# A change to a kernel

A Trainium2 kernel in raw Bass. Each change is traced through the code before it is run; then its result is given, and at the end why.

## The inputs

From the reference program:

~~~python
kernel_name = 'mk_gnn_preln_d1_gnn_r64_9ec9bb'
~~~

The reference program's inputs, by name, type and shape:

~~~text
x: float32 [10000, 512]
src: int32 [5000]
dst: int32 [5000]
L0_gnn_Wp0: float32 [512, 512]
L0_gnn_bp0: float32 [512]
L0_gnn_Wl0: float32 [512, 512]
L0_gnn_bl0: float32 [512]
L0_gnn_Wr0: float32 [512, 512]
L0_gnn_g0: float32 [512]
L0_gnn_be0: float32 [512]
L0_gnn_Wp1: float32 [512, 512]
L0_gnn_bp1: float32 [512]
L0_gnn_Wl1: float32 [512, 512]
L0_gnn_bl1: float32 [512]
L0_gnn_Wr1: float32 [512, 512]
L0_gnn_g1: float32 [512]
L0_gnn_be1: float32 [512]
L0_gnn_Wp2: float32 [512, 512]
L0_gnn_bp2: float32 [512]
L0_gnn_Wl2: float32 [512, 512]
L0_gnn_bl2: float32 [512]
L0_gnn_Wr2: float32 [512, 512]
~~~

## The kernel

This version passes the check below. Parts that the changes do not touch are left out, as marked.

~~~python
from contextlib import ExitStack
import concourse.bass as bass
from concourse import mybir
P = 128
ALU = mybir.AluOpType
ACT = mybir.ActivationFunctionType
F32 = mybir.dt.float32
F32R = mybir.dt.float32r
BF16 = mybir.dt.bfloat16
I32 = mybir.dt.int32
EPS = 1e-5
LAYERS = 3
CONSTS = 12
DMA = 16
RANK_RING = 4
RANK_BANKS = 2
CHUNK = 4
CHUNKS = 2
EDGE_RING = 4
EDGE_BANKS = 2
NODE_RING = 4
NODE_STEPS_BESIDE = {-3: (-4,), -2: (-3,), -1: (-2, -1)}
NODE_STEPS_BESIDE_PE = {-1: (-2, -1), 0: (0,)}
def write_out(count, ring, body):
    return lambda i: body(i // ring, i % ring, lambda d: 0 <= i + d < count)
def sweep(eng, count, ring, low, high, body, begin=None, beside=None):
    first, end = 1 - low // ring, (count - high) // ring
    step = write_out(count, ring, body)
    for i in range(-high if begin is None else begin, first * ring):
        step(i)
    with eng.Fori(first, end) as j:
        for s in range(ring):
            body(j, s, lambda d: True)
    for i in range(end * ring, count - low):
        step(i)
        if beside:
            beside(i)
def sage_kernel(nc, x_in, src_in, dst_in, weights, out):
    N, D = x_in.shape
    E = src_in.shape[0]
    K = D // P
    NODE_TILES = -(-N // P)
    LAST_ROWS = N - (NODE_TILES - 1) * P
    EDGE_TILES = -(-E // P)
    EDGES = EDGE_TILES * P
    EDGE_ROWS = E // EDGE_TILES
    PAD_NODE = NODE_TILES * P
    BIAS_ROW = EDGES
    HALF = EDGES // 2
    STEP = CHUNK * CHUNKS
    STEPS = EDGE_TILES // STEP
    assert EDGE_TILES % STEP == 0
    assert D == 512 and EDGE_ROWS * EDGE_TILES == E and EDGE_ROWS <= P and NODE_TILES < P and HALF < 4096
    with ExitStack() as ctx:
        def sb(name, shape, dt):
            return ctx.enter_context(nc.sbuf_tensor(name, shape, dt))
        def sem(name):
            return ctx.enter_context(nc.semaphore(name))
        def sems(name, n):
            return [sem(f"{name}{i}") for i in range(n)]
        node_x = nc.dram_tensor("node_x", [NODE_TILES * P, D], F32).ap()
        edge_table = nc.dram_tensor("edge_table", [EDGES + 1, D], F32).ap()
        bank = [ctx.enter_context(nc.psum_tensor(f"bank{i}", [P, 512], F32)) for i in range(8)]
# ... lines 64 to 114 left out
        owner = sb("owner", [P, P], I32)
        gathered = sb("gathered", [P, EDGE_RING, D], F32)
        gather_idx = sb("gather_idx", [P, EDGE_RING], I32)
        same = sb("same", [P, EDGE_RING, P], F32R)
        carries = sb("carries", [P, EDGE_RING, P], F32)
        h_pre = sb("h_pre", [P, D], F32)
        h_high = sb("h_high", [P, D], F32R)
        h_low = sb("h_low", [P, D], F32R)
        agg = sb("agg", [P, EDGE_RING, K, P], F32)
        agg_high = sb("agg_high", [P, K, P], F32R)
        agg_low = sb("agg_low", [P, K, P], F32R)
        edge_out = sb("edge_out", [P, EDGE_RING, D], F32)
        xt_high = sb("xt_high", [P, NODE_RING, K, P], F32R)
        xt_low = sb("xt_low", [P, NODE_RING, K, P], F32R)
# ... lines 129 to 133 left out
        def carve(buf, shapes):
            flat, at, views = buf[:].rearrange(buf_axes[len(buf[:].shape)]), 0, []
            for ring, width, dt in shapes:
                words = ring * width // (2 if dt == BF16 else 1)
                view = flat[:, at:at + words].bitcast(dt)
                views.append(view.rearrange("p (s c) -> p s c", s=ring))
                at += words
            assert at <= EDGE_RING * D
            return views
# ... lines 143 to 157 left out
        in_rstd = sb("in_rstd", [P, NODE_RING], F32)
# ... lines 159 to 202 left out
        e_idx = sem("e_idx")
        e_gathered = sems("e_gathered", EDGE_RING)
        e_turned = sem("e_turned")
        e_xt_high = sem("e_xt_high")
# ... lines 207 to 218 left out
        e_out = sem("e_out")
        e_stored = sems("e_stored", EDGE_RING)
        n_loaded = sems("n_loaded", NODE_RING)
        n_residual = sems("n_residual", NODE_RING)
        n_idx = sem("n_idx")
        n_gathered = sems("n_gathered", NODE_RING)
        n_turned = sem("n_turned")
        n_xt_high = sem("n_xt_high")
        n_xt_low = sem("n_xt_low")
        n_product = sem("n_product")
        n_summed = sem("n_summed")
        n_relu = sem("n_relu")
        n_stats = sem("n_stats")
        n_mean = sem("n_mean")
        n_std = sem("n_std")
        n_rstd = sem("n_rstd")
        n_off = sem("n_off")
        n_out = sem("n_out")
        n_stored = sems("n_stored", NODE_RING)
        in_s_stats = sem("in_s_stats")
        in_s_mean = sem("in_s_mean")
        in_s_std = sem("in_s_std")
        in_s_rstd = sem("in_s_rstd")
        in_s_off = sem("in_s_off")
        in_s_done = sem("in_s_done")
        def reach(eng, s, value):
            if not isinstance(value, int) or value > 0:
                eng.wait_ge(s, value)
        class Phase:
            def __init__(self, l, count, ring):
                self.l, self.count, self.ring = l, count, ring
            def at(self, j, s, d):
                return j * self.ring + (s + d), (s + d) % self.ring, j + (s + d) // self.ring
            def tiles(self, t):
                return t + (self.l * self.count + 1)
            def slot(self, slot, turn):
                per_layer = -(-(self.count - slot) // self.ring)
                return turn * DMA + (self.l * per_layer + 1) * DMA
        def over_tiles(row, count=CHUNK):
            return row.rearrange("p (t c) -> p t c", t=1).to_broadcast([P, count, row.shape[1]])
        def over_columns(values, columns=P):
            return values.rearrange("p (t c) -> p t c", c=1).to_broadcast([P, values.shape[1], columns])
        def edges(l):
            return Phase(l, EDGE_TILES, EDGE_RING)
        def nodes(l):
            return Phase(l, NODE_TILES, NODE_RING)
        def all_edge_rows_stored(eng, l):
            for s in range(EDGE_RING):
                eng.wait_ge(e_stored[s], DMA * (l + 1) * (-(-(EDGE_TILES - s) // EDGE_RING)))
        def all_nodes_stored(eng, l):
            for s in range(NODE_RING):
                eng.wait_ge(n_stored[s], DMA * (l + 1) * (-(-(NODE_TILES - s) // NODE_RING)))
        block = ctx.enter_context(nc.Block())
        @block.sync
        def _(sp):
            def load_weights(l, ms):
                for m in ms:
                    if l:
                        sp.wait_ge(w_low_done[m], K * l)
                        sp.wait_ge(w_high_done[m], K * l)
                        if l > 1 and m == "p":
                            sp.wait_ge(bias_product["p"], l - 1)
                        if l > 1 and m == "r":
                            sp.wait_ge(bias_product["l"], l - 1)
                    sp.dma_start(stage[m][:], weights[l]["W" + m].rearrange("(k p) n -> p k n", p=P)
                                 ).then_inc(w_loaded[m], DMA)
            def load_biases(l):
                for m in "pl":
                    if l:
                        sp.wait_ge(bias_done[m], l)
                    sp.dma_start(bias_stage[m][:], weights[l]["b" + m].rearrange("(a n) -> a n", a=1)
                                 .to_broadcast([P, D])).then_inc(bias_loaded[m], DMA)
            def load_affine(l):
                if l > 1:
                    sp.wait_ge(w_low_done["r"], K * l)
                    sp.wait_ge(w_high_done["r"], K * l)
                    sp.wait_ge(w_low_done["p"], K * l)
                    sp.wait_ge(shift_done, l - 1)
                for buf, name in ((gain, "g"), (shift, "be")):
                    sp.dma_start(buf[:], weights[l][name]).then_inc(affine_loaded, DMA)
# ... lines 299 to 301 left out
            sp.dma_start(src_i[0:EDGE_ROWS, :], src_in.rearrange("(p t) -> p t", t=EDGE_TILES)
                         ).then_inc(graph_loaded, DMA)
            load_weights(0, "plr")
            load_biases(0)
            for l in range(LAYERS):
                if l + 1 < LAYERS:
                    load_affine(l + 1)
                    load_weights(l + 1, "pl")
                sp.wait_ge(bias_done["l"], l + 1)
                sp.dma_start(edge_table[BIAS_ROW:BIAS_ROW + 1, :], bias["l"][0:1, :]
                             ).then_inc(bias_stored, DMA)
                ph = nodes(l)
                source = x_in if l == 0 else node_x
                target = out if l == LAYERS - 1 else node_x
                def load_nodes(t, slot):
                    rows = P if not isinstance(t, int) or t < NODE_TILES - 1 or l else LAST_ROWS
                    sp.dma_start(x_tile[0:rows, slot, :], source[bass.ds(t * P, rows), :]
                                 ).then_inc(n_loaded[slot], DMA)
                if l:
                    all_nodes_stored(sp, l - 1)
                    sp.wait_ge(n_turned, NODE_TILES * l)
                else:
                    sp.wait_ge(rows_cleared, 2)
                for t in range(NODE_RING):
                    load_nodes(t, t)
                ph = edges(l)
                def store_edges(j, s, alive):
                    t, slot, turn = ph.at(j, s, 0)
                    sp.wait_ge(e_out, ph.tiles(t))
                    sp.dma_start(edge_table[bass.ds(t * P, P), :], edge_out[:, slot, :]
                                 ).then_inc(e_stored[slot], DMA)
                sweep(sp, EDGE_TILES, EDGE_RING, 0, 0, store_edges)
                if l + 1 < LAYERS:
                    load_biases(l + 1)
                    load_weights(l + 1, "r")
                ph = nodes(l)
                def move_nodes(j, s, alive):
                    if alive(5) and j * NODE_RING + s + 5 >= NODE_RING if isinstance(j, int) else True:
                        t, slot, turn = ph.at(j, s, 5)
                        sp.wait_ge(n_turned, ph.tiles(t - NODE_RING))
                        load_nodes(t, slot)
                    if alive(-2):
                        t, slot, turn = ph.at(j, s, -2)
                        last = isinstance(t, int) and t == NODE_TILES - 1 and l == LAYERS - 1
                        rows = LAST_ROWS if last else P
                        sp.wait_ge(n_out, ph.tiles(t))
                        sp.dma_start(target[bass.ds(t * P, rows), :], y[0:rows, slot, :]
                                     ).then_inc(n_stored[slot], DMA)
                    if l == LAYERS - 1 and alive(3):
                        t, slot, turn = ph.at(j, s, 3)
                        rows = P if not isinstance(t, int) or t < NODE_TILES - 1 else LAST_ROWS
                        if not isinstance(t, int) or t >= NODE_RING:
                            sp.wait_ge(n_out, ph.tiles(t - NODE_RING))
                        sp.dma_start(residual[0:rows, slot, :], x_in[bass.ds(t * P, rows), :]
                                     ).then_inc(n_residual[slot], DMA)
                sweep(sp, NODE_TILES, NODE_RING, -2, 5, move_nodes)
            all_nodes_stored(sp, LAYERS - 1)
        @block.gpsimd
        def _(pool):
            def triangle(buf, compare, sign=1):
                nc.gpsimd.affine_select(out=buf[:], in_=ones[:], compare_op=compare, fill=0.0, base=0,
                                        pattern=[[sign, P]], channel_multiplier=-sign).then_inc(consts, 1)
            nc.gpsimd.memset(dst_i[:], PAD_NODE).then_inc(pads_done, 1)
            nc.gpsimd.memset(src_i[:], 0).then_inc(pads_done, 1)
            nc.gpsimd.memset(ones[:], 1.0).then_inc(memset_done, 1)
# ... lines 367 to 371 left out
            nc.gpsimd.iota(column_no[:], pattern=[[1, P]], base=0, channel_multiplier=0,
                           allow_small_or_imprecise_dtypes=True).then_inc(consts, 1)
            nc.gpsimd.iota(partition_no[:], pattern=[[1, 1]], base=0, channel_multiplier=1,
                           allow_small_or_imprecise_dtypes=True).then_inc(consts, 1)
            nc.gpsimd.memset(eps[:], EPS).then_inc(consts, 1)
            nc.gpsimd.memset(ones_b[:], 1.0).then_inc(consts, 1)
# ... lines 378 to 386 left out
            def diagonals(j, c, first):
                chunk, slots = j * CHUNKS + c, slice(c * CHUNK, (c + 1) * CHUNK)
                tiles = bass.ds(chunk * CHUNK, CHUNK)
                if not first:
                    pool.wait_ge(row_done, (chunk - (CHUNKS - 1)) * CHUNK)
                for diag, digit in ((diag_hi, hi_f), (diag_lo, lo_f)):
                    last = nc.gpsimd.tensor_tensor(diag[:, slots, :], over_tiles(ident_b[:]),
                                                   over_columns(digit[:, tiles]), ALU.mult)
                last.then_inc(diag_done, 1)
            def low_halves(m):
                for k in range(K):
                    pool.wait_ge(w_high_done[m], k + 1)
                    nc.gpsimd.tensor_tensor(w_low[m][:, k, :], stage[m][:, k, :], w_high[m][:, k, :].bitcast(F32),
                                            ALU.subtract).then_inc(w_low_done[m], 1)
            for c in range(CHUNKS):
                diagonals(0, c, True)
            low_halves("p")
            low_halves("l")
# ... lines 405 to 409 left out
            nc.gpsimd.memset(residual[:], 0.0).then_inc(rows_cleared, 1)
            def indexed(count, ring, ahead, low, copy, issue, also=None):
                def step(j, s, alive):
                    def tile(d):
                        return j + (s + d) // ring, (s + d) % ring, j * ring + (s + d)
                    if alive(ahead + 1) or alive(ahead):
                        copy(*tile(ahead + 1), alive(ahead + 1), alive(ahead))
                    if alive(ahead):
                        issue(*tile(ahead))
                    if also:
                        also(j, s, alive)
                sweep(pool, count, ring, low, ahead + 1, step)
            pool.wait_ge(sorted_ready, 1)
            for l in range(LAYERS):
                ph = edges(l)
                if l:
                    all_nodes_stored(pool, l - 1)
                def copy_index(ph, idx_copied, gathers, freed, idx_buf, table):
                    def copy(j, s, t, exists, before):
                        if before:
                            pool.wait_ge(idx_copied, ph.tiles(t - 1))
                            reach(pool, freed, ph.tiles(t - 1 - ph.ring))
                        if exists:
                            reach(pool, gathers[s], ph.slot(s, j - 1))
                            nc.gpsimd.tensor_copy(idx_buf[:, s:s + 1], table[:, bass.ds(t, 1)]
                                                  ).then_inc(idx_copied, 1)
                    return copy
                def add_bias(j, s, alive):
                    if alive(-2):
                        t, slot, turn = edges(l).at(j, s, -2)
                        pool.wait_ge(e_scaled, edges(l).tiles(t))
                        nc.gpsimd.tensor_tensor(edge_out[:, slot, :], edge_out[:, slot, :], bias["l"][:], ALU.add
                                                ).then_inc(e_out, 1)
                def gather_sources(j, s, t):
                    nc.gpsimd.indirect_dma_start(
                        out=gathered[:, s, :], out_offset=None, in_=x_in if l == 0 else node_x,
                        in_offset=bass.IndirectOffsetOnAxis(ap=gather_idx[:, s:s + 1], axis=0)
                    ).then_inc(e_gathered[s], DMA)
                pool.wait_ge(bias_done["l"], l + 1)
                indexed(EDGE_TILES, EDGE_RING, 4 if l == 0 else 3, -2,
                        copy_index(ph, e_idx, e_gathered, e_turned, gather_idx, sorted_src), gather_sources,
                        add_bias)
# ... lines 452 to 456 left out
                def gather_edge_rows(j, s, t):
                    nc.gpsimd.indirect_dma_start(
                        out=edge_row[:, s, :], out_offset=None, in_=edge_table,
                        in_offset=bass.IndirectOffsetOnAxis(ap=owner_idx[:, s:s + 1], axis=0)
                    ).then_inc(n_gathered[s], DMA)
# ... lines 462 to 464 left out
        def _(pe):
            def split_product(psum, a_high, a_low, m):
                for k in range(K):
                    nc.tensor.matmul(psum, a_low[:, k, :], w_high[m][:, k, :], start=(k == 0), stop=False)
                    nc.tensor.matmul(psum, a_high[:, k, :], w_low[m][:, k, :], start=False, stop=False)
                    last = nc.tensor.matmul(psum, a_high[:, k, :], w_high[m][:, k, :],
                                            start=False, stop=(k == K - 1))
                return last
            def shift_product(m, of, l):
                pe.wait_ge(shift_done, l)
                pe.wait_ge(w_loaded[of], DMA * (l + 1))
                if l > 1:
                    pe.wait_ge(bias_done[m], l)
                for k in range(K):
                    last = nc.tensor.matmul(bank[6 if m == "p" else 7][:], shift_cols[:, k, :],
                                            stage[of][:, k, :], start=(k == 0), stop=(k == K - 1))
                last.then_inc(bias_product[m], 1)
            pe.wait_ge(consts, CONSTS)
            def count_chunk(chunk, first, last):
                pe.wait_ge(hot_done, chunk + 1)
                for i in range(CHUNK):
                    t = bass.ds(chunk * CHUNK + i, 1)
                    hot_hi, hot_lo = (hot[:, a, t, :].rearrange("p t c -> p (t c)") for a in range(2))
                    start, stop = first and i == 0, last and i == CHUNK - 1
                    nc.tensor.matmul(bank[0][:, 0:P], hot_lo, hot_hi, start=start, stop=stop, skip_group_check=True)
                    done = nc.tensor.matmul(bank[1][:, 0:P], hot_hi, hot_lo, start=start, stop=stop,
                                            skip_group_check=True)
                done.then_inc(counted, 1)
# ... lines 493 to 508 left out
            nc.tensor.matmul(bank[5][:, 0:P], ident[:], start[:], start=True, stop=False,
                             skip_group_check=True).then_inc(table_added, 1)
            def rank_step(j, s, alive):
                if alive(1):
# ... lines 513 to 518 left out
                    hot_hi = hot[:, 0, bass.ds(t, 1), :].rearrange("p t c -> p (t c)")
                    nc.tensor.matmul(row[:, 0:P], ones_b[:], diag_lo[:, slot, :], start=True, stop=False)
                    nc.tensor.matmul(row[:, 0:P], digit_b[:], diag_hi[:, slot, :], start=False, stop=True)
                    nc.tensor.matmul(bank[6 + slot % RANK_BANKS][:, 0:P], hot_hi, ident_b[:], start=True, stop=True
                                     ).then_inc(row_done, 1)
                if alive(0):
# ... lines 525 to 527 left out
                    nc.tensor.matmul(bank[5][:, 0:P], hot_hi, hot_lo, start=False,
                                     stop=False, skip_group_check=True).then_inc(table_added, 1)
                    pe.wait_ge(hot_t_done, t + 1)
                    reach(pe, rank_read, t - 1)
                    nc.tensor.matmul(bank[2 + slot % RANK_BANKS][:, 0:2 * P], hot_t[:, slot, :],
                                     lookup[:, slot, :], start=True, stop=True
                                     ).then_inc(looked_up, 1)
            sweep(pe, EDGE_TILES, STEP, 0, 1, rank_step)
            def sort_chunk(j, c, first, last):
                pe.wait_ge(placed_done, j * CHUNKS + (c + 1))
                for i in range(CHUNK):
                    slot = c * CHUNK + i
                    done = nc.tensor.matmul(bank[4][:, 0:3 * EDGE_TILES], place[:, slot, :], placed[:, slot, :],
                                            start=first and i == 0, stop=last and i == CHUNK - 1,
                                            skip_group_check=True)
                done.then_inc(sorted_chunk, 1)
            for c in range(CHUNKS):
# ... lines 545 to 550 left out
            for l in range(LAYERS):
                ph = edges(l)
                if l:
                    pe.wait_ge(n_summed, NODE_TILES * l)
                    shift_product("p", "p", l)
                    shift_product("l", "r", l)
                for m in "pl":
                    pe.wait_ge(w_low_done[m], K * (l + 1))
                def sum_bank(slot):
                    return bank[4 if l == 0 else 4 + slot % EDGE_BANKS]
                def edge_step(j, s, alive):
                    if alive(1):
                        t, slot, turn = ph.at(j, s, 1)
                        if l == 0:
                            pe.wait_ge(in_s_done, t + 1)
                        else:
                            pe.wait_ge(e_gathered[slot], ph.slot(slot, turn))
                        reach(pe, e_xt_low, ph.tiles(t - EDGE_BANKS))
# ... lines 569 to 577 left out
                    if alive(-1):
                        t, slot, turn = ph.at(j, s, -1)
                        pe.wait_ge(e_masks, ph.tiles(t))
                        pe.wait_ge(e_h_low, ph.tiles(t))
                        reach(pe, e_agg, ph.tiles(t - (1 if l == 0 else EDGE_BANKS)))
                        for k in range(K):
                            cols = slice(k * P, (k + 1) * P)
                            nc.tensor.matmul(sum_bank(slot)[:, cols], h_low[:, cols], same[:, slot, :],
                                             start=True, stop=False)
                            last = nc.tensor.matmul(sum_bank(slot)[:, cols], h_high[:, cols],
                                                    same[:, slot, :], start=False, stop=True)
                        last.then_inc(e_summed, 1)
                    if l == 0 and alive(2):
# ... lines 591 to 593 left out
                        cols = slice(slot * P, (slot + 1) * P)
                        nc.tensor.matmul(bank[5][:, cols], ones_b[:], diag_lo[:, slot, :], start=True, stop=False)
                        nc.tensor.matmul(bank[5][:, cols], digit_b[:], diag_hi[:, slot, :], start=False, stop=True
                                         ).then_inc(srow_done, 1)
                    if alive(0):
                        t, slot, turn = ph.at(j, s, 0)
                        pe.wait_ge(e_xt_low, ph.tiles(t))
                        reach(pe, e_h_pre, ph.tiles(t - EDGE_BANKS))
                        split_product(bank[2 + slot % EDGE_BANKS][:], xt_high[:, slot], xt_low[:, slot], "p"
                                      ).then_inc(e_projected, 1)
                nph = nodes(l)
                def node_step(j, s, alive):
                    if alive(2):
                        t, slot, turn = nph.at(j, s, 2)
                        if l == 0:
                            pe.wait_ge(in_s_done, t + (EDGE_TILES + 1))
                        else:
                            pe.wait_ge(n_loaded[slot], nph.slot(slot, turn))
                        reach(pe, n_xt_low, nph.tiles(t - NODE_RING))
                        for k in range(K):
                            last = nc.tensor.transpose(bank[slot][:, k * P:(k + 1) * P],
                                                       x_tile[:, slot, k * P:(k + 1) * P], ident[:])
                        last.then_inc(n_turned, 1)
                    if alive(0):
                        t, slot, turn = nph.at(j, s, 0)
                        if isinstance(t, int) and t == 0:
                            pe.wait_ge(w_low_done["r"], K * (l + 1))
                            pe.wait_ge(e_agg, EDGE_TILES * (l + 1))
                        pe.wait_ge(n_xt_low, nph.tiles(t))
                        reach(pe, n_summed, nph.tiles(t - NODE_RING))
                        split_product(bank[4 + slot][:], xt_high[:, slot], xt_low[:, slot], "r"
                                      ).then_inc(n_product, 1)
                def beside_edges(i):
                    for n in NODE_STEPS_BESIDE_PE.get(i - EDGE_TILES, ()):
                        write_out(NODE_TILES, NODE_RING, node_step)(n)
                sweep(pe, EDGE_TILES, EDGE_RING, -2, 2 if l == 0 else 1, edge_step,
                      beside=beside_edges)
                sweep(pe, NODE_TILES, NODE_RING, 0, 2, node_step,
                      begin=1)
        @block.scalar
        def _(act):
            act.wait_ge(consts, CONSTS)
            def high_of(m, l, k):
                act.wait_ge(w_loaded[m], DMA * (l + 1))
                if l and m != "l":
                    act.wait_ge(affine_loaded, 2 * DMA * l)
                    scale = gain[:, k:k + 1]
                else:
                    scale = 1.0
                nc.scalar.activation(w_high[m][:, k, :], stage[m][:, k, :], ACT.Identity, scale=scale
                                     ).then_inc(w_high_done[m], 1)
            for m in "plr":
                for k in range(K):
                    high_of(m, 0, k)
            for m in "pl":
                act.wait_ge(bias_loaded[m], DMA)
                nc.scalar.activation(bias[m][:], bias_stage[m][:], ACT.Identity).then_inc(bias_done[m], 1)
            act.wait_ge(digits, 6)
            act.wait_ge(lookup_counts, RANK_RING)
            def rank_step(j, s, alive):
                if alive(0):
# ... lines 655 to 659 left out
                if alive(1):
# ... lines 661 to 663 left out
                    nc.scalar.activation(hot_t[:, slot, :], bank[6 + slot % RANK_BANKS][:, 0:P], ACT.Identity
                                         ).then_inc(hot_t_done, 1)
            sweep(act, EDGE_TILES, STEP, 0, 1, rank_step)
            act.wait_ge(sorted_copied, 7)
            def in_std_of(t, base, slot):
                act.wait_ge(in_s_mean, t + (base + 1))
                nc.scalar.activation(in_std[:, slot:slot + 1], in_mean[:, slot, 1:2], ACT.Sqrt,
                                     bias=eps[:]).then_inc(in_s_std, 1)
            def in_centre(t, base, slot, buf):
                act.wait_ge(in_s_off, t + (base + 1))
                nc.scalar.activation(buf[:, slot, :], buf[:, slot, :], ACT.Identity,
                                     bias=in_off[:, slot:slot + 1]).then_inc(in_s_done, 1)
            for l in range(LAYERS):
                ph = edges(l)
                turned_act = ACT.Relu if l == 0 else ACT.Identity
                if l:
                    act.wait_ge(n_product, NODE_TILES * l)
                def edge_step(j, s, alive):
                    if l == 0 and alive(2):
                        t, slot, turn = ph.at(j, s, 2)
                        in_std_of(t, 0, slot)
                    if alive(1):
                        t, slot, turn = ph.at(j, s, 1)
                        act.wait_ge(e_turned, ph.tiles(t))
                        reach(act, e_projected, ph.tiles(t - EDGE_RING))
                        nc.scalar.activation(xt_high[:, slot].rearrange("p k m -> p (k m)"), bank[slot % EDGE_BANKS][:],
                                             turned_act).then_inc(e_xt_high, 1)
# ... lines 691 to 714 left out
                    if l == 0 and alive(3):
                        t, slot, turn = ph.at(j, s, 3)
                        reach(act, srow_done, t - (EDGE_RING - 1))
                        nc.scalar.activation(diag_hi[:, slot, :], ident_b[:], ACT.Identity,
                                             scale=sorted_hi[:, bass.ds(t, 1)])
                        nc.scalar.activation(diag_lo[:, slot, :], ident_b[:], ACT.Identity,
                                             scale=sorted_lo[:, bass.ds(t, 1)]).then_inc(sdiag_done, 1)
                    if l and isinstance(j, int) and 0 <= j * EDGE_RING + s < K:
                        high_of("r", l, j * EDGE_RING + s)
                nph = nodes(l)
                def node_step(j, s, alive):
                    if alive(2):
                        t, slot, turn = nph.at(j, s, 2)
                        if isinstance(t, int) and t == 0:
                            act.wait_ge(e_projected, EDGE_TILES * (l + 1))
                        act.wait_ge(n_turned, nph.tiles(t))
                        reach(act, n_product, nph.tiles(t - NODE_RING))
                        nc.scalar.activation(xt_high[:, slot].rearrange("p k m -> p (k m)"), bank[slot][:],
                                             turned_act).then_inc(n_xt_high, 1)
                    if l == 0 and alive(3):
                        t, slot, turn = nph.at(j, s, 3)
                        in_std_of(t, EDGE_TILES, slot)
                    if l + 1 < LAYERS and alive(-2):
                        t, slot, turn = nph.at(j, s, -2)
                        act.wait_ge(n_mean, nph.tiles(t))
                        nc.scalar.activation(ln_std[:, slot:slot + 1], ln_mean[:, slot, 1:2], ACT.Sqrt,
                                             bias=eps[:]).then_inc(n_std, 1)
                    if l + 1 < LAYERS and alive(-1):
                        t, slot, turn = nph.at(j, s, -1)
                        act.wait_ge(n_summed, nph.tiles(t))
                        nc.scalar.activation(y[:, slot, :], y[:, slot, :], ACT.Relu).then_inc(n_relu, 1)
                    if l == 0 and alive(3):
                        t, slot, turn = nph.at(j, s, 3)
                        in_centre(t, EDGE_TILES, slot, x_tile)
                    if l == 0 and alive(-2):
                        t, slot, turn = nph.at(j, s, -2)
                        act.wait_ge(n_off, nph.tiles(t))
                        nc.scalar.activation(y[:, slot, :], y[:, slot, :], ACT.Identity,
                                             bias=ln_off[:, slot:slot + 1], scale=ln_rstd[:, slot:slot + 1]
                                             ).then_inc(n_out, 1)
                    if l + 1 < LAYERS and isinstance(j, int) and 0 <= j * NODE_RING + s < 2 * K:
                        i = j * NODE_RING + s
                        high_of("pl"[i // K], l + 1, i % K)
                def beside_edges(i):
                    for n in NODE_STEPS_BESIDE.get(i - EDGE_TILES, ()):
                        write_out(NODE_TILES, NODE_RING, node_step)(n)
                sweep(act, EDGE_TILES, EDGE_RING, -2, 3 if l == 0 else 1, edge_step,
                      beside=beside_edges)
                act.wait_ge(e_product, EDGE_TILES * (l + 1))
                sweep(act, NODE_TILES, NODE_RING, -2 if l + 1 < LAYERS else 0, 3 if l == 0 else 2, node_step,
                      begin=0)
        @block.vector
        def _(dve):
            V = nc.vector
            dve.wait_ge(consts, CONSTS)
            V.memset(dst_row[:, 0:1], -1.0).then_inc(digits, 1)
            def low_of(m, l, k):
                dve.wait_ge(w_high_done[m], K * l + k + 1)
                scaled = l and m != "l"
                V.scalar_tensor_tensor(out=w_low[m][:, k, :], in0=stage[m][:, k, :],
                                       scalar=gain[:, k:k + 1] if scaled else 1.0,
                                       in1=w_high[m][:, k, :].bitcast(F32), op0=ALU.mult, op1=ALU.subtract
                                       ).then_inc(w_low_done[m], 1)
            def shifted_bias(m, l):
                dve.wait_ge(bias_loaded[m], DMA * (l + 1))
                dve.wait_ge(bias_product[m], l)
                V.tensor_tensor(bias[m][:], bank[6 if m == "p" else 7][:], bias_stage[m][:], ALU.add
                                ).then_inc(bias_done[m], 1)
            dve.wait_ge(graph_loaded, 2 * DMA)
            V.tensor_scalar(hi_i[:], dst_i[:], 7, None, ALU.arith_shift_right).then_inc(digits, 1)
            V.tensor_scalar(lo_i[:], dst_i[:], 127, None, ALU.bitwise_and).then_inc(digits, 1)
            V.tensor_copy(dst_f[:], dst_i[:]).then_inc(digits, 1)
            dve.wait_ge(digits, 4)
            V.tensor_copy(hi_f[:], hi_i[:]).then_inc(digits, 1)
            V.tensor_copy(lo_f[:], lo_i[:]).then_inc(digits, 1)
            dve.wait_ge(digits, 6)
            with dve.Fori(0, STEPS) as j:
                for c in range(CHUNKS):
# ... lines 793 to 818 left out
            def rank_step(j, s, alive):
# ... lines 820 to 826 left out
                if alive(0):
# ... lines 828 to 836 left out
                    last.then_inc(rank_read, 1)
            sweep(dve, EDGE_TILES, STEP, 0, 1, rank_step)
            dve.wait_ge(rank_read, EDGE_TILES)
            dve.wait_ge(prep, 11)
# ... lines 841 to 850 left out
            def bring(j, c, first):
                chunk, slots = j * CHUNKS + c, slice(c * CHUNK, (c + 1) * CHUNK)
                t = bass.ds(j * STEP + c * CHUNK, CHUNK)
                if not first:
                    dve.wait_ge(sorted_chunk, chunk - (CHUNKS - 1))
                V.tensor_tensor(place_tile[:, slots, :], over_tiles(column_no[:, 0:EDGE_TILES]),
# ... lines 857 to 866 left out
            for c in range(CHUNKS):
                bring(0, c, True)
            with dve.Fori(1, STEPS) as j:
                for c in range(CHUNKS):
# ... lines 871 to 884 left out
            def stats(buf, out_stats, slot, done):
                V.bn_stats(out_stats[:, slot, :], buf[:, slot, :]).then_inc(done, 1)
            def moments(out_mean, in_s, slot, done):
                V.bn_aggr(out_mean[:, slot, :], in_s[:, slot, :]).then_inc(done, 1)
            def in_scale(t, base, slot):
                dve.wait_ge(in_s_std, t + (base + 1))
                V.reciprocal(in_rstd[:, slot:slot + 1], in_std[:, slot:slot + 1]).then_inc(in_s_rstd, 1)
            def in_offset(t, base, slot):
                dve.wait_ge(in_s_mean, t + (base + 1))
                V.tensor_scalar(in_off[:, slot:slot + 1], in_mean[:, slot, 0:1], -1.0, None, ALU.mult
                                ).then_inc(in_s_off, 1)
            def xt_low_of(l, slot, bank_no):
                turned = bank[bank_no][:]
                high = xt_high[:, slot].rearrange("p k m -> p (k m)").bitcast(F32)
                low = xt_low[:, slot].rearrange("p k m -> p (k m)")
                if l == 0:
                    return V.scalar_tensor_tensor(out=low, in0=turned, scalar=0.0, in1=high,
                                                  op0=ALU.max, op1=ALU.subtract)
                return V.tensor_tensor(low, turned, high, ALU.subtract)
            for l in range(LAYERS):
# ... lines 905 to 908 left out
                def sum_bank(slot):
                    return bank[4 if l == 0 else 4 + slot % EDGE_BANKS]
                def edge_step(j, s, alive):
# ... lines 912 to 941 left out
                    if alive(-1):
                        t, slot, turn = ph.at(j, s, -1)
                        dve.wait_ge(e_summed, ph.tiles(t))
                        if isinstance(t, int) and t == 0:
                            V.tensor_copy(agg[:, slot].rearrange("p k m -> p (k m)"), sum_bank(slot)[:]
                                          ).then_inc(e_agg, 1)
                        else:
                            dve.wait_ge(e_agg, ph.tiles(t - 1))
                            dve.wait_ge(e_masks, ph.tiles(t))
                            for k in range(K):
                                last = V.scalar_tensor_tensor(
                                    out=agg[:, slot, k, :], in0=carries[:, slot, :],
                                    scalar=agg[:, (slot - 1) % EDGE_RING, k, P - 1:P],
                                    in1=sum_bank(slot)[:, k * P:(k + 1) * P], op0=ALU.mult, op1=ALU.add)
                            last.then_inc(e_agg, 1)
# ... lines 957 to 959 left out
                    if alive(0):
# ... lines 961 to 963 left out
                        if l == 0:
                            dve.wait_ge(in_s_rstd, t + 1)
                            last = V.scalar_tensor_tensor(
                                out=h_pre[:], in0=bank[2 + slot % EDGE_BANKS][:], scalar=in_rstd[:, slot:slot + 1],
                                in1=bias["p"][:], op0=ALU.mult, op1=ALU.add)
                        else:
                            last = V.tensor_tensor(h_pre[:], bank[2 + slot % EDGE_BANKS][:], bias["p"][:], ALU.add)
                        last.then_inc(e_h_pre, 1)
                        dve.wait_ge(e_h_high, ph.tiles(t))
                        V.scalar_tensor_tensor(out=h_low[:], in0=h_pre[:], scalar=0.0,
                                               in1=h_high[:].bitcast(F32), op0=ALU.max, op1=ALU.subtract
                                               ).then_inc(e_h_low, 1)
                    if l and isinstance(j, int) and 0 <= j * EDGE_RING + s < K:
                        low_of("r", l, j * EDGE_RING + s)
                nph = nodes(l)
                def node_step(j, s, alive):
                    norms = l + 1 < LAYERS
                    if l == 0 and alive(4):
                        t, slot, turn = nph.at(j, s, 4)
# ... lines 983 to 1003 left out
                    elif l == 0 and alive(4):
                        dve.drain()
                    if 0 < l < LAYERS - 1 and alive(-2):
                        t, slot, turn = nph.at(j, s, -2)
                        dve.wait_ge(n_std, nph.tiles(t))
# ... lines 1009 to 1016 left out
                    if l == 0 and alive(2):
                        t, slot, turn = nph.at(j, s, 2)
                        in_scale(t, EDGE_TILES, slot)
                    if 0 < l < LAYERS - 1 and alive(-2):
                        t, slot, turn = nph.at(j, s, -2)
                        dve.wait_ge(n_rstd, nph.tiles(t))
                        V.tensor_scalar(y[:, slot, :], y[:, slot, :], ln_mean[:, slot, 0:1],
                                        ln_rstd[:, slot:slot + 1], ALU.subtract, ALU.mult
                                        ).then_inc(n_out, 1)
                    if alive(0):
                        t, slot, turn = nph.at(j, s, 0)
                        if norms and alive(-1):
                            dve.wait_ge(n_stats, nph.tiles(t - 1))
                        dve.wait_ge(n_product, nph.tiles(t))
                        dve.wait_ge(n_gathered[slot], nph.slot(slot, turn))
                        reach(dve, n_stored[slot], nph.slot(slot, turn - 1))
                        if l == 0:
                            dve.wait_ge(in_s_rstd, t + (EDGE_TILES + 1))
                            last = V.scalar_tensor_tensor(
                                out=y[:, slot, :], in0=bank[4 + slot][:], scalar=in_rstd[:, slot:slot + 1],
                                in1=edge_row[:, slot, :], op0=ALU.mult, op1=ALU.add)
                        else:
                            last = V.tensor_tensor(y[:, slot, :], bank[4 + slot][:], edge_row[:, slot, :], ALU.add)
                        last.then_inc(n_summed, 1)
                        if l == LAYERS - 1:
                            dve.wait_ge(n_summed, nph.tiles(t))
                            last_layer = Phase(0, NODE_TILES, NODE_RING)
                            dve.wait_ge(n_residual[slot], last_layer.slot(slot, turn))
                            V.tensor_tensor(y[:, slot, :], y[:, slot, :], residual[:, slot, :], ALU.add
                                            ).then_inc(n_out, 1)
                    elif norms and alive(-1):
                        dve.drain()
                    if norms and alive(-1):
                        t, slot, turn = nph.at(j, s, -1)
                        moments(ln_mean, ln_stats, slot, n_mean)
                    if l + 1 < LAYERS and isinstance(j, int) and 0 <= j * NODE_RING + s < 2 * K:
                        i = j * NODE_RING + s
                        low_of("pl"[i // K], l + 1, i % K)
                def beside_edges(i):
                    for n in NODE_STEPS_BESIDE.get(i - EDGE_TILES, ()):
                        write_out(NODE_TILES, NODE_RING, node_step)(n)
                sweep(dve, EDGE_TILES, EDGE_RING, -1, 3 if l == 0 else 1, edge_step,
                      beside=beside_edges)
                if l + 1 < LAYERS:
                    dve.wait_ge(affine_loaded, 2 * DMA * (l + 1))
                    for k in range(K):
                        last = V.tensor_scalar(shift_cols[:, k, :], ones[:], shift[:, k:k + 1], None, ALU.mult)
                    last.then_inc(shift_done, 1)
                sweep(dve, NODE_TILES, NODE_RING, -2 if l + 1 < LAYERS else 0, 4 if l == 0 else 2, node_step,
                      begin=0)
def kernel(**inputs):
    import numpy as np
    import concourse.bacc as bacc
    from concourse.bass_utils import run_bass_kernel_spmd
    nc = bacc.Bacc("TRN2", target_bir_lowering=False, num_devices=1)
    arrays = {}
    def given(name, a):
        a = np.ascontiguousarray(a)
        arrays[name] = a
        return nc.dram_tensor(name, a.shape, mybir.dt.from_np(a.dtype), kind="ExternalInput").ap()
    x = given("x", inputs["x"])
    src = given("src", inputs["src"])
    dst = given("dst", inputs["dst"])
    weights = []
    for l in range(LAYERS):
        w = {}
        for m in "plr":
            w["W" + m] = given(f"W{m}{l}_t", np.asarray(inputs[f"L0_gnn_W{m}{l}"]).T)
        for m in "pl":
            w["b" + m] = given(f"b{m}{l}", inputs[f"L0_gnn_b{m}{l}"])
        if l:
            for name in ("g", "be"):
                column = np.asarray(inputs[f"L0_gnn_{name}{l - 1}"]).reshape(-1, P).T
                w[name] = given(f"{name}{l - 1}", column)
        weights.append(w)
    out = nc.dram_tensor("out", arrays["x"].shape, F32, kind="ExternalOutput").ap()
    sage_kernel(nc, x, src, dst, weights, out)
    r = run_bass_kernel_spmd(nc, [arrays], core_ids=[0])
    return r.results[0]["out"]
~~~

## The check

Each version is built for the chip and then run in the instruction-level simulator with its race detector on. The run must end, and the outputs must be finite and agree with the reference within bounds. A version can fail by a data race, a semaphore race, a deadlock, NaN or inf, wrong values, a read of memory that it has not written, or a refusal by the build. The simulator fills memory that was never written with NaN and refuses most reads of bytes that still belong to an earlier tile. The race detector takes semaphore waits and drains, with what follows from them, as order. Queue order serves between TensorE's matmuls and transposes, except in the row-tile case below; on another engine it does not order a compute instruction's write after an earlier compute instruction's read, whatever the distance. It also counts as data races, when nothing orders them, two engines on one PSUM bank and 32-partition quadrant, reads included; two matmuls from different row tiles of one tiling mode into one bank and quadrant; and two Pool instructions in which different Q7 cores both read or both write the same 16 partitions, the cores being counted from each operand's start partition. A wait on an engine's compute instruction covers its earlier compute instructions. Most reads of SBUF or PSUM bytes last written under another tensor's name are refused, padding included.

## Change 1, to the kernel above

~~~diff
--- before.py
+++ after.py
@@ -19,10 +19,11 @@
 EDGE_RING = 4
 EDGE_BANKS = 2
 NODE_RING = 4
-NODE_STEPS_BESIDE = {-3: (-4,), -2: (-3,), -1: (-2, -1)}
-NODE_STEPS_BESIDE_PE = {-1: (-2, -1), 0: (0,)}
-def write_out(count, ring, body):
-    return lambda i: body(i // ring, i % ring, lambda d: 0 <= i + d < count)
+NODE_STEPS_BESIDE = {-3: (-4,), -2: (-3,), -1: (-2, -1), 0: (0,)}
+NODE_STEPS_AHEAD = 3
+NODES_BESIDE = (NODE_RING, NODE_RING + 1)
+def write_out(count, ring, body, part=lambda d: True):
+    return lambda i: body(i // ring, i % ring, lambda d: 0 <= i + d < count and part(d))
 def sweep(eng, count, ring, low, high, body, begin=None, beside=None):
     first, end = 1 - low // ring, (count - high) // ring
     step = write_out(count, ring, body)
@@ -254,6 +255,10 @@
             def slot(self, slot, turn):
                 per_layer = -(-(self.count - slot) // self.ring)
                 return turn * DMA + (self.l * per_layer + 1) * DMA
+        def ahead(d):
+            return d > 0
+        def behind(d):
+            return d <= 0
         def over_tiles(row, count=CHUNK):
             return row.rearrange("p (t c) -> p t c", t=1).to_broadcast([P, count, row.shape[1]])
         def over_columns(values, columns=P):
@@ -330,13 +335,21 @@
                     sp.wait_ge(e_out, ph.tiles(t))
                     sp.dma_start(edge_table[bass.ds(t * P, P), :], edge_out[:, slot, :]
                                  ).then_inc(e_stored[slot], DMA)
-                sweep(sp, EDGE_TILES, EDGE_RING, 0, 0, store_edges)
-                if l + 1 < LAYERS:
-                    load_biases(l + 1)
-                    load_weights(l + 1, "r")
+                nph = nodes(l)
+                def load_next(t):
+                    sp.wait_ge(n_turned, nph.tiles(t - NODE_RING))
+                    load_nodes(t, t % NODE_RING)
+                def beside_edges(i):
+                    if i == EDGE_TILES - 2:
+                        for t in NODES_BESIDE:
+                            load_next(t)
+                sweep(sp, EDGE_TILES, EDGE_RING, 0, 2, store_edges, begin=0, beside=beside_edges)
                 ph = nodes(l)
                 def move_nodes(j, s, alive):
-                    if alive(5) and j * NODE_RING + s + 5 >= NODE_RING if isinstance(j, int) else True:
+                    if l + 1 < LAYERS and isinstance(j, int) and j * NODE_RING + s == NODE_RING:
+                        load_biases(l + 1)
+                        load_weights(l + 1, "r")
+                    if alive(5) and (not isinstance(j, int) or j * NODE_RING + s + 5 > NODES_BESIDE[-1]):
                         t, slot, turn = ph.at(j, s, 5)
                         sp.wait_ge(n_turned, ph.tiles(t - NODE_RING))
                         load_nodes(t, slot)
@@ -624,7 +637,7 @@
                         split_product(bank[4 + slot][:], xt_high[:, slot], xt_low[:, slot], "r"
                                       ).then_inc(n_product, 1)
                 def beside_edges(i):
-                    for n in NODE_STEPS_BESIDE_PE.get(i - EDGE_TILES, ()):
+                    for n in NODE_STEPS_BESIDE.get(i - EDGE_TILES, ()):
                         write_out(NODE_TILES, NODE_RING, node_step)(n)
                 sweep(pe, EDGE_TILES, EDGE_RING, -2, 2 if l == 0 else 1, edge_step,
                       beside=beside_edges)
@@ -752,17 +765,21 @@
                         nc.scalar.activation(y[:, slot, :], y[:, slot, :], ACT.Identity,
                                              bias=ln_off[:, slot:slot + 1], scale=ln_rstd[:, slot:slot + 1]
                                              ).then_inc(n_out, 1)
-                    if l + 1 < LAYERS and isinstance(j, int) and 0 <= j * NODE_RING + s < 2 * K:
+                    if l + 1 < LAYERS and alive(0) and isinstance(j, int) and j * NODE_RING + s < 2 * K:
                         i = j * NODE_RING + s
                         high_of("pl"[i // K], l + 1, i % K)
                 def beside_edges(i):
                     for n in NODE_STEPS_BESIDE.get(i - EDGE_TILES, ()):
-                        write_out(NODE_TILES, NODE_RING, node_step)(n)
+                        write_out(NODE_TILES, NODE_RING, node_step, ahead)(n)
                 sweep(act, EDGE_TILES, EDGE_RING, -2, 3 if l == 0 else 1, edge_step,
                       beside=beside_edges)
                 act.wait_ge(e_product, EDGE_TILES * (l + 1))
+                for n in range(1, NODE_STEPS_AHEAD):
+                    write_out(NODE_TILES, NODE_RING, node_step, ahead)(n)
+                for n in range(NODE_STEPS_AHEAD):
+                    write_out(NODE_TILES, NODE_RING, node_step, behind)(n)
                 sweep(act, NODE_TILES, NODE_RING, -2 if l + 1 < LAYERS else 0, 3 if l == 0 else 2, node_step,
-                      begin=0)
+                      begin=NODE_STEPS_AHEAD)
         @block.vector
         def _(dve):
             V = nc.vector
@@ -1049,12 +1066,12 @@
                     if norms and alive(-1):
                         t, slot, turn = nph.at(j, s, -1)
                         moments(ln_mean, ln_stats, slot, n_mean)
-                    if l + 1 < LAYERS and isinstance(j, int) and 0 <= j * NODE_RING + s < 2 * K:
+                    if l + 1 < LAYERS and alive(0) and isinstance(j, int) and j * NODE_RING + s < 2 * K:
                         i = j * NODE_RING + s
                         low_of("pl"[i // K], l + 1, i % K)
                 def beside_edges(i):
                     for n in NODE_STEPS_BESIDE.get(i - EDGE_TILES, ()):
-                        write_out(NODE_TILES, NODE_RING, node_step)(n)
+                        write_out(NODE_TILES, NODE_RING, node_step, ahead)(n)
                 sweep(dve, EDGE_TILES, EDGE_RING, -1, 3 if l == 0 else 1, edge_step,
                       beside=beside_edges)
                 if l + 1 < LAYERS:
@@ -1062,8 +1079,12 @@
                     for k in range(K):
                         last = V.tensor_scalar(shift_cols[:, k, :], ones[:], shift[:, k:k + 1], None, ALU.mult)
                     last.then_inc(shift_done, 1)
+                for n in range(1, NODE_STEPS_AHEAD):
+                    write_out(NODE_TILES, NODE_RING, node_step, ahead)(n)
+                for n in range(NODE_STEPS_AHEAD):
+                    write_out(NODE_TILES, NODE_RING, node_step, behind)(n)
                 sweep(dve, NODE_TILES, NODE_RING, -2 if l + 1 < LAYERS else 0, 4 if l == 0 else 2, node_step,
-                      begin=0)
+                      begin=NODE_STEPS_AHEAD)
 def kernel(**inputs):
     import numpy as np
     import concourse.bacc as bacc
~~~

### Trace

1. The hunks, in order.
- Constants: `NODE_STEPS_BESIDE` gains `0: (0,)`; `NODE_STEPS_AHEAD = 3` and `NODES_BESIDE = (4, 5)` are new; `write_out` takes a `part` filter on `alive`.
- `ahead` (d > 0) and `behind` (d <= 0).
- SP: the store sweep becomes (0, 2) with `begin=0` and a beside hook loading nodes 4 and 5 (`n_turned`, `n_loaded`, `x_tile`). `load_biases` and `load_weights(l + 1, "r")` move to node step 4. The load test becomes `> NODES_BESIDE[-1]`.
- PE: it uses the common beside table.
- ACT: weight splits gated on `alive(0)`; beside steps ahead-only; then ahead 1, 2, behind 0, 1, 2, and the sweep from 3.
- DVE: the same gating, the same order, the sweep from 3. It touches `in_rstd`, `y`, `xt_low`, `w_low`.

2. SP edge stores. EDGE_TILES (ET) is a multiple of 8. With low 0 and high 2, first = 1 and end = ET/4 - 1. The trips are 0..3, Fori to ET-5, then ET-4..ET-1. `store_edges` ignores `alive`, so each tile is stored once. The hook fires at i = ET-2, inside the tail.

3. Can SP block forever at the hook? It waits `n_turned` >= tiles(0), then tiles(1), before store ET-1. PE turns nodes 0 and 1 at its i = ET-1, after edge step ET-1. In layer 0 that needs `in_s_done` for nodes 0 and 1, from ACT steps -3 and -2, whose `x_tile` data was loaded up front. Neither needs the store of edge ET-1. Store ET-2 waits `e_out`, which comes from Pool's `add_bias` at its step ET. The printed lines show no consumer of node 4 in the steps that these two `n_turned` waits need. It closes.

4. SP loads. The node sweep starts at -5. The test i + 5 > 5 first holds at i = 1, giving t = 6; tiles 4 and 5 were loaded beside. Slot 0 takes tile 4 only after `n_turned` of tile 0, so no load is lost or repeated.

5. Moved weight and bias loads. i = 4 lies in the written-out prologue (-5..7), so `isinstance(j, int)` holds and they are issued once. Their waits travel with them inside `load_weights` and `load_biases`. Consumers are the next layer's `shift_product`, `shifted_bias` and `high_of("r")`, with waits on the loaded semaphores, and `low_of("r")`, which waits `w_high_done`. Fine.

6. PE. Steps -4 and -3 have neither alive(2) nor alive(0): t would be -2, -1. Steps -2, -1 still run at ET-1 and step 0 at ET. The PE order is unchanged, and `begin=1` follows.

7. Weight splits on ACT and DVE. With `ahead`, alive(0) is false, so beside steps emit none. With `behind`, steps 0, 1, 2 emit i = 0, 1, 2; the prologue emits 3..7. Eight pieces, each once. ACT's first such write follows `act.wait_ge(e_product, ...)`, and DVE's waits `w_high_done`. Fine.

8. Does the new order deadlock? ACT ahead 2 waits `n_turned` of tile 4, from PE step 2. PE step 2 needs `in_s_done` of tile 4, which is ACT ahead 1, and `n_xt_low` of tile 0. PE product 0 is at its beside step, so `n_product` for tile 0 comes before ahead 2 needs it. PE first needs `n_summed` of tile 0 at step 4. DVE's `alive(4)` at ahead 2 touches tile 6, loaded at SP step 1, before any `n_out` wait at SP step 2. No cycle appears in the printed lines; part of DVE node_step is left out.

9. Rings, now that ahead runs up to step 2 before behind starts at 0. A tile written ahead with offset d reaches t = 2 + d while tile 0 is not yet consumed. `xt_high`, slot 0: tile 4 is written at ahead 2, guarded by `reach(act, n_product, nph.tiles(t - NODE_RING))`, and PE has read tile 0 by then. Fine.

10. The same question for `in_rstd = sb("in_rstd", [P, NODE_RING], F32)`, four columns. The writer is DVE, layer 0: `if l == 0 and alive(2): ... in_scale(t, EDGE_TILES, slot)`. Trips: -2 → tile 0, column 0; -1 → tile 1, column 1; 0 → tile 2, column 2; ahead 1 → tile 3, column 3; ahead 2 → tile 4, column 0.
The reader is in `alive(0)`: `scalar=in_rstd[:, slot:slot + 1]` for `y`. Tile 0 is read at behind 0, which is now after ahead 2. Previously step 0 read column 0 before step 2 overwrote it. Only column 0 is hit, since tile 5 is scaled at step 3, after behind 1 has read column 1.

11. Is the tile 4 reciprocal at least ordered with the tile 0 read? `in_scale` raises `in_s_rstd` to ET + 5. The reader waits only `dve.wait_ge(in_s_rstd, t + (EDGE_TILES + 1))`, which is ET + 1 for t = 0 and was met by tile 0's reciprocal. Its other waits are `n_product` 1 (PE step 0), `n_gathered[0]` from Pool, and a skipped `reach` on `n_stored`. None follows from the tile 4 reciprocal: PE's product of tile 0 uses no `in_rstd`, and the Pool gather does not either. In behind 0, `alive(-1)`, `alive(-2)` and `alive(4)` are false, so the visible `elif ... dve.drain()` branches do not fire. After `in_scale` in ahead 2, no other printed DVE instruction of layer 0 is emitted in that step.
The two are thus neighbouring Vector instructions, a [P,1] write followed by its use as a pointer scalar, with no wait. The Trainium skill, in its VectorE page on DRAIN, says a same-engine read-after-write of a per-partition scalar is unsafe without a semaphore and was measured stale. Queue order does not serve on this engine.

12. Value side: if the reciprocal lands first, tile 0 is scaled with tile 4's 1/std, which is wrong. If it is stale, tile 0 is right by luck. Either way the access pair is unordered.

13. Remaining places. `in_std` slot 0 is rewritten for tile 5's predecessors only after `in_s_mean`, and its reader is the ahead `in_scale`. `edge_row` and `y` are touched only in behind parts, in their old order. Left-out lines hold the layer-norm pieces; no claim rests on them.

14. Weighing: the missing order on `in_rstd` column 0 in layer 0 holds on every schedule and is met first, when the race detector sees the tile 0 sum. The wrong scale for tile 0 is the second consequence and would only be compared at the end. The forecast is a data race on `in_rstd`, with wrong values as the alternative.

Verdict before the run: it fails with a data race (chance of passing: 4 in 100).

### Result

The version failed with a data race.

~~~text
RaceCondition: Single-core race (core 0)
READ(in_rstd) without proper synchronization with prior op WRITE(in_rstd) which is DVE instruction #797, but this READ is only synchronized with DVE instructions through #793.
Prior Instruction I-8462 : DVE Reciprocal wait:S[in_s_std]>=45 out=[dt.float32@in_rstd_set:[[4, 128], [1, 1]]] in=[dt.float32@in_std_set:[[4, 128], [1, 1]]]  update:S[in_s_rstd]++1
Current Instruction I-8466 : DVE TensorScalarPtr wait:S[in_s_rstd]>=41 out=[dt.float32@y_set:[[2048, 128], [1, 512]]] in=[dt.float32@bank4_set:[[512, 128], [1, 512]], dt.float32@in_rstd_set:[[4, 128], [1, 1]], dt.float32@edge_row_set:[[2048, 128], [1, 512]]] op0=AluOpType.mult reverse0=False op1=AluOpType.add reverse1=False apply_transpose=False is_tensor_scalar_addr=False is_scalar_tensor_tensor=True is_tensor_tensor_scan=False negate_second_output=False  update:S[n_summed]++1
~~~

## Trying a fix

Steps 10 and 11 found it: I-8462 is node tile 4's `Reciprocal` (`in_s_std` 45), I-8466 tile 0's sum (`in_s_rstd` 41). The repair must keep column 0 until behind 0; scaling one tile later does so and keeps every ahead step.

~~~diff
--- before.py
+++ after.py
@@ -1032,6 +1032,6 @@
                         t, slot, turn = nph.at(j, s, 4)
                         moments(in_mean, in_stats, slot, in_s_mean)
-                    if l == 0 and alive(2):
-                        t, slot, turn = nph.at(j, s, 2)
+                    if l == 0 and alive(1):
+                        t, slot, turn = nph.at(j, s, 1)
                         in_scale(t, EDGE_TILES, slot)
                     if 0 < l < LAYERS - 1 and alive(-2):
~~~

Ahead 2 now scales tile 3; tile 4 waits for step 3, after behind 1 has waited `n_stats` of tile 0, which covers tile 0's sum. Each tile is still scaled once, one step before use. `in_std` is held longer, yet DVE step 0 makes tile 4's mean after step -1 has scaled tile 0, and ACT waits for it. A second race in left-out DVE lines is the main risk, a moderate one. Chance of passing: 82 in 100.

The patched version passed the check.

The run confirms that scaling one tile later leaves no fault the check finds; it was not run on a chip. The patch cures the order itself, keeping all three ahead steps but giving up one step of lead for every layer 0 node reciprocal, tile 4's before behind 0 included. The forecast's "DVE step 0 makes tile 4's mean" rests on the offset 4 of `moments`, which the patch's context prints without its guard. The line that raises `n_stats` in layer 0 is left out, so what its wait covers is inferred.

## Why change 1 failed

The deciding rule is in the code: node tiles four apart share a column of `in_rstd`, so a tile's scale must follow the use of the tile four before it. Before the change, step 0 read its column two steps before step 2 refilled it, and step 1 waited `n_stats` of tile 0 between them, which likely covered the sum.

A chip could be harmed (not run): if tile 4's reciprocal lands before the read, tile 0 is scaled by tile 4's value. A stale read would give tile 0 its own value. Nothing in the code decides which of the two happens.

The trace in hindsight. Steps 10 and 11 decided it and hold. Step 11's "with no wait" is loose: as the step itself lists, the code puts waits on `n_product`, `n_gathered` and `in_s_rstd` before the read, but none covers tile 4's reciprocal. Step 13 is imprecise in "rewritten for tile 5's predecessors": column 0 of `in_std` takes tile 4 at ACT ahead 1, tile 5 takes column 1. Its dismissal of `in_std` leans partly on left-out DVE lines. The patched version's pass supports, for the check, the steps on SP stores and loads, on the gating of the weight splits and on step 8's order, since it still runs ahead step 2 before behind step 0.

To carry over. When a pipelined step is split so that its ahead parts run several steps before its behind parts, add the producer's offset to the last ahead step and compare with the first tile not yet consumed, for every ring buffer. In this kernel 2 + 2 reached tile 4 in a ring of 4 while tile 0 was unread. Where a compute instruction's write comes round to a slot still in use, it is safe only if a wait or an explicit drain orders it after the old tile's last read, as `reach` on `n_product` does for `xt_high`; `in_rstd` had neither.
